# A change to a kernel

A Trainium2 kernel in Tile for eight cores. Each change is traced through the code before it is run; then its result is given, and at the end why.

## The inputs

From the reference program:

~~~python
kernel_name = 'mk_decoder_postln_d1_seqx_r8_98181a'
~~~

The reference program's inputs, by name, type and shape, before any split over the cores:

~~~text
x: bfloat16 [16, 128, 128]
ctx_1024: bfloat16 [16, 128, 128]
L0_attn_Wq: bfloat16 [128, 128]
L0_attn_bq: bfloat16 [128]
L0_attn_Wk: bfloat16 [128, 128]
L0_attn_bk: bfloat16 [128]
L0_attn_Wv: bfloat16 [128, 128]
L0_attn_bv: bfloat16 [128]
L0_attn_Wo: bfloat16 [128, 128]
L0_attn_bo: bfloat16 [128]
L0_attn_rel_k: bfloat16 [41, 8]
L0_attn_rel_v: bfloat16 [41, 8]
L0_xattn_Wq: bfloat16 [128, 128]
L0_xattn_bq: bfloat16 [128]
L0_xattn_Wk: bfloat16 [128, 128]
L0_xattn_bk: bfloat16 [128]
L0_xattn_Wv: bfloat16 [128, 128]
L0_xattn_bv: bfloat16 [128]
L0_xattn_Wo: bfloat16 [128, 128]
L0_xattn_bo: bfloat16 [128]
L0_ffn_router_w: bfloat16 [128, 8]
L0_ffn_router_b: bfloat16 [8]
L0_ffn_sw1: bfloat16 [128, 256]
L0_ffn_sb1: bfloat16 [256]
L0_ffn_sw2: bfloat16 [256, 128]
L0_ffn_sb2: bfloat16 [128]
L0_ffn_rw1: bfloat16 [8, 128, 256]
L0_ffn_rb1: bfloat16 [8, 256]
L0_ffn_rw2: bfloat16 [8, 256, 128]
L0_ffn_rb2: bfloat16 [8, 128]
~~~

## The kernel

This version passes the check below.

~~~python
import concourse.bass as bass
from concourse import mybir
BF = mybir.dt.bfloat16
F32 = mybir.dt.float32
I32 = mybir.dt.int32
ACTF = mybir.ActivationFunctionType
ALU = mybir.AluOpType
EN = mybir.EngineType
WARM = {'xT_p': 8, 'WTv_p': 1, 'x1T_p_1': 1, 'r2_0': 1, 'lg_1': 1, 'y_1': 1}
EPS = 1e-5
SCALE = 8.0 ** -0.5
ALL = [list(range(8))]
def input_shard_spec():
    s = (("core_a", "core_b", "hbm"), None, None)
    return {"x": s, "ctx_1024": s}
def V(t, p0, np_, off, dims):
    pst = t.ap[0][0]
    return bass.AP(t.tensor, t.offset + p0 * pst + off, [[pst, np_]] + [list(d) for d in dims])
def kernel(tc, ins, outs):
    nc = tc.nc
    out = outs[0][:, :, :]
    g_ = lambda k: ins[k][tuple(slice(None) for _ in ins[k].shape)]
    A = "L0_attn_"
    X = "L0_xattn_"
    FF = "L0_ffn_"
    sb = tc.alloc_tile_pool(name="sb", bufs=1)
    dr = tc.alloc_tile_pool(name="dr", bufs=1, space=bass.MemoryType.DRAM)
    psp = tc.alloc_tile_pool(name="ps", bufs=1, space=bass.MemoryType.PSUM)
    def st(shape, dt, name):
        return sb.tile(shape, dt, name=name)
    def mm(o, lhsT, rhs, start, stop):
        nc.tensor.matmul(o, lhsT=lhsT, rhs=rhs, start=start, stop=stop, skip_group_check=True)
    ones = st([128, 512], BF, "ones")
    def ps(shape, dt, bank, name):
        t = psp.tile([128, 512], F32, offset=bank * 2048, name=name)
        for _ in range(WARM.get(name, 0)):
            mm(t[:], ones[:, 0:128], ones[:], True, True)
        v = t[:] if dt == F32 else t[:].bitcast(dt)
        n = 1
        for k in shape[1:]:
            n *= k
        v = v[0:shape[0], 0:n]
        if len(shape) > 2:
            names = "abcd"[:len(shape) - 1]
            v = v.rearrange(f"p ({' '.join(names)}) -> p {' '.join(names)}", **dict(zip(names, shape[1:])))
        return v
    sy, gp, ve, sc = nc.sync, nc.gpsimd, nc.vector, nc.scalar
    AX = mybir.AxisListType.X
    col = lambda k: g_(k).rearrange("(n o) -> n o", o=1)
    bc = lambda k: g_(k).rearrange("(o n) -> o n", o=1).to_broadcast([128, g_(k).shape[0]])
    xt = st([128, 2, 128], BF, "xt")
    ctxt = st([128, 2, 128], BF, "ctxt")
    W = st([128, 8, 128], BF, "W")
    bcol = st([128, 4], BF, "bcol")
    bbc = st([128, 4, 128], BF, "bbc")
    relk_in = st([41, 8], BF, "relk_in")
    V2 = st([128, 128, 9], BF, "V2")
    rw_in = st([128, 8], BF, "rw_in")
    rbb_in = st([128, 8], BF, "rbb_in")
    rw = st([128, 8], BF, "rw")
    rbb = st([128, 8], BF, "rbb")
    b1p = st([128, 128], BF, "b1p")
    rb2p = st([128, 128], BF, "rb2p")
    w1 = st([128, 9, 256], BF, "w1")
    w2 = st([128, 9, 2, 128], BF, "w2")
    relv = dr.tile([255, 9], BF, name="relv")
    rv = g_(A + "rel_v")
    ident = st([128, 128], BF, "ident")
    m16 = st([128, 16], F32, "m16")
    M16 = st([128, 16, 64], BF, "M16")
    m4 = st([128, 4], F32, "m4")
    mj = st([128, 4], F32, "mj")
    mb = st([128, 2], F32, "mb")
    mneg = st([128, 128], BF, "mneg")
    vx = st([128, 2, 16, 9], BF, "vx")
    vS = st([128, 2, 16, 9], BF, "vS")
    wgtP = [st([128, 128], BF, f"wgtP{u}") for u in range(2)]
    def prologue_loads():
        ve.memset(ones[:], 1.0)
        gp.memset(ident[:], 1.0)
        gp.affine_select(out=ident[:], in_=ident[:], pattern=[[-1, 128]], compare_op=ALU.is_equal,
                         fill=0.0, base=0, channel_multiplier=1)
        gp.memset(m16[:], 1.0)
        gp.affine_select(out=m16[:], in_=m16[:], pattern=[[-8, 16]], compare_op=ALU.is_ge,
                         fill=0.0, base=0, channel_multiplier=1)
        gp.affine_select(out=m16[:], in_=m16[:], pattern=[[8, 16]], compare_op=ALU.is_ge,
                         fill=0.0, base=7, channel_multiplier=-1)
        sy.dma_start(out=xt[:], in_=g_("x").rearrange("b q e -> q b e"))
        sc.dma_start(out=W[:, 0, :], in_=g_(A + "Wq"))
        sy.dma_start(out=W[:, 1, :], in_=g_(A + "Wk"))
        sc.dma_start(out=relk_in[:], in_=g_(A + "rel_k"))
        sy.dma_start(out=bcol[:, 0:1], in_=col(A + "bq"))
        sy.dma_start(out=bcol[:, 1:2], in_=col(A + "bk"))
        sy.dma_start(out=W[:, 2, :], in_=g_(A + "Wv"))
        sy.dma_start(out=W[:, 3, :], in_=g_(A + "Wo"))
        gp.dma_start(out=relv[107:148, 0:8], in_=rv)
        gp.dma_start(out=relv[0:107, 0:8], in_=rv[0:1, :].to_broadcast([107, 8]))
        gp.dma_start(out=relv[148:255, 0:8], in_=rv[40:41, :].to_broadcast([107, 8]))
        gp.dma_start(out=relv[:, 8:9].rearrange("r o -> o r"), in_=ones[0:1, 0:255])
        sy.dma_start(out=bbc[:, 0, :], in_=bc(A + "bv"))
        sy.dma_start(out=ctxt[:], in_=g_("ctx_1024").rearrange("b q e -> q b e"))
        sy.dma_start(out=W[:, 5, :], in_=g_(X + "Wk"))
        sy.dma_start(out=W[:, 6, :], in_=g_(X + "Wv"))
        sy.dma_start(out=W[:, 4, :], in_=g_(X + "Wq"))
        sy.dma_start(out=W[:, 7, :], in_=g_(X + "Wo"))
        ve.tensor_copy(out=M16[:], in_=V(m16, 0, 128, 0, [[1, 16], [0, 64]]))
        ve.tensor_reduce(out=m4[:], in_=m16[:].rearrange("p (a i) -> p i a", i=4), axis=AX, op=ALU.add)
        for s in range(4):
            ve.tensor_reduce(out=mj[:, s:s + 1], in_=m16[:, 4 * (3 - s):4 * (3 - s) + 4], axis=AX, op=ALU.add)
        ve.tensor_reduce(out=mb[:], in_=m16[:].rearrange("p (a b c) -> p b a c", b=2, c=2),
                         axis=mybir.AxisListType.XY, op=ALU.add)
        gp.memset(b1p[:], 0.0)
        gp.memset(rb2p[:], 0.0)
        gp.memset(mneg[:], 0.0)
        gp.affine_select(out=mneg[:], in_=mneg[:], pattern=[[1, 128]], compare_op=ALU.is_ge,
                         fill=-1e30, base=0, channel_multiplier=-1)
    def late_loads():
        gp.memset(vS[:], 1.0)
        gp.dma_start(out=bbc[:, 1, :], in_=bc(A + "bo"))
        gp.dma_start(out=bcol[:, 2:3], in_=col(X + "bq"))
        gp.dma_start(out=bcol[:, 3:4], in_=col(X + "bk"))
        gp.dma_start(out=bbc[:, 2, :], in_=bc(X + "bv"))
        gp.dma_start(out=bbc[:, 3, :], in_=bc(X + "bo"))
        gp.memset(vx[:], 1.0)
        for u in range(2):
            gp.memset(wgtP[u][:], 0.0)
            gp.memset(wgtP[u][:, 8:9], 1.0)
        sy.dma_start(out=rw_in[:], in_=g_(FF + "router_w"))
        sy.dma_start(out=rbb_in[:], in_=bc(FF + "router_b"))
        gp.tensor_scalar(out=rw[:], in0=rw_in[:], scalar1=0.5, scalar2=None, op0=ALU.mult)
        gp.tensor_scalar(out=rbb[:], in0=rbb_in[:], scalar1=0.5, scalar2=None, op0=ALU.mult)
        sy.dma_start(out=b1p[0:16, :], in_=g_(FF + "rb1").rearrange("e (c n) -> (e c) n", c=2))
        sy.dma_start(out=b1p[16:18, :], in_=g_(FF + "sb1").rearrange("(c n) -> c n", c=2))
        sy.dma_start(out=rb2p[0:8, :], in_=g_(FF + "rb2"))
        sy.dma_start(out=rb2p[8:9, :], in_=g_(FF + "sb2").rearrange("(o n) -> o n", o=1))
        sy.dma_start(out=V2[:].rearrange("k q d -> k (q d)"),
                     in_=bass.AP(relv.tensor, relv.offset, [[9, 128], [1, 128 * 9]]))
        sy.dma_start(out=w1[:, 8, :], in_=g_(FF + "sw1"))
        rw1 = g_(FF + "rw1").rearrange("e d h -> d e h")
        rw2 = g_(FF + "rw2").rearrange("e (c h) d -> h e c d", c=2)
        for k in range(2):
            s_ = slice(4 * k, 4 * k + 4)
            sy.dma_start(out=w1[:, s_, :], in_=rw1[:, s_, :])
        sy.dma_start(out=w2[:, 8, :, :], in_=g_(FF + "sw2").rearrange("(c h) d -> h c d", c=2))
        for e in range(8):
            sy.dma_start(out=w2[:, e, :, :], in_=rw2[:, e])
    xT = st([128, 2, 128], BF, "xT")
    WT = st([128, 8, 128], BF, "WT")
    relk = st([41, 16, 8], BF, "relk")
    relp = st([128, 256], BF, "relp")
    kS = st([128, 2, 128], BF, "kS")
    qT = st([128, 2, 2, 64], BF, "qT")
    qB = st([128, 2, 16, 2, 64], BF, "qB")
    q_p = [None, None]
    def proj_self():
        xT_p = ps([128, 2, 128], BF, 0, "xT_p")
        for b in range(2):
            nc.tensor.transpose(xT_p[:, b, :], xt[:, b, :], ident[:])
        ve.tensor_copy(out=xT[:], in_=xT_p[:])
        WTa_p = ps([128, 2, 128], BF, 1, "WTa_p")
        for i in range(2):
            nc.tensor.transpose(WTa_p[:, i, :], W[:, i, :], ident[:])
            sc.copy(out=WT[:, i, :], in_=WTa_p[:, i, :])
        ve.tensor_copy(out=relk[:], in_=V(relk_in, 0, 41, 0, [[0, 16], [1, 8]]))
        for u in range(2):
            q_p[u] = ps([128, 2, 64], F32, 4 + u, f"q_p{u}")
            mm(q_p[u][:], WT[:, 0, :], xT[:, :, 64 * u:64 * u + 64], True, True)
        k_p = ps([128, 2, 128], F32, 6, "k_p")
        mm(k_p[:].rearrange("p b q -> p (b q)"), WT[:, 1, :], xT[:].rearrange("e b q -> e (b q)"), True, True)
        relp_p = ps([128, 41], F32, 2, "relp_p")
        mm(relp_p[:], relk[:].rearrange("r h d -> r (h d)"), ident[0:41, 0:41], True, True)
        sc.activation(kS[:], k_p[:], ACTF.Identity, bias=bcol[:, 1:2])
        sc.copy(out=relp[:, 107:148], in_=relp_p[:])
        gp.tensor_copy(out=relp[:, 0:107], in_=relp[:, 107:108].to_broadcast([128, 107]))
        gp.tensor_copy(out=relp[:, 148:256], in_=relp[:, 147:148].to_broadcast([128, 108]))
        for u in range(2):
            ve.tensor_scalar(out=qT[:, u], in0=q_p[u][:], scalar1=bcol[:, 0:1], scalar2=None, op0=ALU.add)
            for i in range(2):
                ve.tensor_tensor(out=V(qB, 0, 128, 2048 * u + 32 * i, [[128, 16], [64, 2], [1, 32]]),
                                 in0=V(qT, 0, 128, 128 * u + 32 * i, [[0, 16], [64, 2], [1, 32]]),
                                 in1=V(M16, 0, 128, 32 * i, [[64, 16], [0, 2], [1, 32]]), op=ALU.mult)
    def prep_v_T():
        t = ps([128, 2, 128], BF, 6, "WTv_p")
        for i in range(2):
            nc.tensor.transpose(t[:, i, :], W[:, 2 + i, :], ident[:])
        sc.copy(out=WT[:, 2:4, :], in_=t[:])
    def prep_v():
        v_p = ps([128, 2, 128], F32, 7, "v_p")
        for b in range(2):
            mm(v_p[:, b, :], xT[:, b, :], WT[:, 2, :], b == 0, True)
        ve.tensor_tensor(out=vS[:, :, :, 0:8], in0=v_p[:].rearrange("p b (h d) -> p b h d", d=8),
                         in1=V(bbc, 0, 128, 0, [[0, 2], [8, 16], [1, 8]]), op=ALU.add)
    WoR = st([128, 8, 8, 16], BF, "WoR")
    Wo2 = st([128, 8, 2, 128], BF, "Wo2")
    def prep_wo_a():
        sc.copy(out=WoR[:], in_=V(W, 0, 128, 3 * 128, [[1, 8], [0, 8], [8, 16]]))
    def prep_wo_b():
        t = ps([128, 8, 128], BF, 6, "Wo2_p")
        for d in range(8):
            nc.tensor.transpose(t[:, d, :], WoR[:, d].rearrange("p a h -> p (a h)"), ident[:])
        for b in range(2):
            ve.tensor_scalar(out=Wo2[:, :, b, :], in0=t[:], scalar1=mb[:, b:b + 1], scalar2=None, op0=ALU.mult)
    ctxT = st([128, 2, 128], BF, "ctxT")
    kX = st([128, 2, 128], BF, "kX")
    def prep_x_a():
        t = ps([128, 6, 128], BF, 4, "WTx_p")
        for b in range(2):
            nc.tensor.transpose(t[:, b, :], ctxt[:, b, :], ident[:])
        for i in (1, 2, 0, 3):
            nc.tensor.transpose(t[:, 2 + i, :], W[:, 4 + i, :], ident[:])
        sc.copy(out=ctxT[:], in_=t[:, 0:2])
        sc.copy(out=WT[:, 4:8, :], in_=t[:, 2:6])
    def prep_x_b():
        t2 = ps([128, 2, 2, 128], F32, 5, "kvx_p")
        mm(t2[:, 0].rearrange("p b q -> p (b q)"), WT[:, 5, :], ctxT[:].rearrange("e b q -> e (b q)"), True, True)
        mm(t2[:, 1], ident[:], V(bbc, 0, 128, 256, [[0, 2], [1, 128]]), False, False)
        for b in range(2):
            mm(t2[:, 1, b, :], ctxT[:, b, :], WT[:, 6, :], False, True)
        sc.activation(kX[:], t2[:, 0], ACTF.Identity, bias=bcol[:, 3:4])
        sc.copy(out=vx[:, :, :, 0:8], in_=t2[:, 1].rearrange("p b (h d) -> p b h d", d=8))
    class Unit:
        def __init__(s, u, sfx=""):
            s.u, s.sfx, s.b0 = u, sfx + str(u), 4 * u
            s.P = s.st([128, 64, 32], BF, "P")
        def st(s, shape, dt, name):
            return st(shape, dt, name + "_" + s.sfx)
        def ps(s, shape, dt, k, name):
            return ps(shape, dt, s.b0 + k, name + "_" + s.sfx)
        def scores(s, j):
            u = s.u
            S = s.ps([128, 16, 32], F32, j, f"S{j}")
            for b in range(2):
                mm(V(S, 0, 128, 16 * b, [[1, 16], [32, 16]]), kS[:, b, :], qB[:, u, :, b, 16 * j:16 * j + 16], b == 0, False)
            for qq in range(16):
                q = 64 * u + 16 * j + qq
                mm(S[:, qq, :], relp[:, 127 - q:255 - q], V(qB, 0, 128, 2048 * u + 16 * j + qq, [[64, 2], [128, 16]]),
                   False, qq == 15)
            sc.activation(s.P[:, 16 * j:16 * j + 16, :], S[:], ACTF.Exp, scale=SCALE)
        def rel_mm(s, k):
            if k == 0:
                s.B = [s.ps([128, 8, 4, 9], F32, i, f"B{i}") for i in range(2)]
            for g in range(8):
                mm(s.B[k][:, g], s.P[:, 32 * k + 4 * g:32 * k + 4 * g + 4, :].rearrange("k q m -> k (q m)"),
                   V(V2, 0, 128, 9 * (124 - 64 * s.u - 32 * k - 4 * g), [[1, 36]]), g == 0, True)
        def rel_norm(s):
            rB = s.st([128, 16], F32, "rB")
            s.Bn = s.st([128, 64, 8], BF, "Bn")
            rm = s.st([128, 4, 16], F32, "rm")
            for k in range(2):
                ve.reciprocal(out=rB[:, 8 * k:8 * k + 8], in_=s.B[k][:, :, 0, 8])
                yield
            ve.tensor_tensor(out=rm[:], in0=V(rB, 0, 128, 0, [[0, 4], [1, 16]]),
                             in1=V(mj, 0, 128, 0, [[1, 4], [0, 16]]), op=ALU.mult)
            yield
            for k in range(2):
                ve.tensor_tensor(out=V(s.Bn, 0, 128, 256 * k + 24, [[-8, 4], [32, 8], [1, 8]]),
                                 in0=V(s.B[k], 0, 128, 0, [[9, 4], [36, 8], [1, 8]]),
                                 in1=V(rm, 0, 128, 8 * k, [[16, 4], [1, 8], [0, 8]]), op=ALU.mult)
                yield
        def val_mm(s):
            s.O = s.ps([128, 16, 2, 9], F32, 2, "O")
            for h in range(16):
                mm(s.O[:, h], V(s.P, 0, 128, h, [[16, 128]]), vS[:, :, h, :], h == 0, h == 15)
        def norm(s, O, tag):
            rO = s.st([128, 16], F32, "rO" + tag)
            ve.reciprocal(out=rO[:], in_=O[:, :, 0, 8])
            yield
            s.On = s.st([128, 2, 16, 8], BF, "On" + tag)
            ve.tensor_tensor(out=s.On[:], in0=V(O, 0, 128, 0, [[9, 2], [18, 16], [1, 8]]),
                             in1=V(rO, 0, 128, 0, [[0, 2], [1, 16], [0, 8]]), op=ALU.mult)
            yield
        def r1_pre(s):
            u = s.u
            s.r = s.ps([128, 128], F32, 3, "r1")
            mm(s.r[:], ident[:], bbc[:, 1, :], True, False)
            for b in range(2):
                mm(s.r[64 * b:64 * b + 64], xT[:, b, 64 * u:64 * u + 64], ident[:], False, False)
        def r1_rel(s):
            for d in range(8):
                for b in range(2):
                    mm(s.r[64 * b:64 * b + 64], V(s.Bn, 0, 128, d, [[8, 64]]), Wo2[:, d, b, :], False, False)
        def onT(s, bank, tag, eng):
            t = s.ps([128, 2, 128], BF, bank, "OT_p" + tag)
            for b in range(2):
                nc.tensor.transpose(t[:, b], s.On[:, b].rearrange("p h d -> p (h d)"), ident[:])
            s.OT = s.st([128, 2, 64], BF, "OT" + tag)
            eng(out=s.OT[:], in_=V(t, 0, 128, 0, [[129, 2], [2, 64]]))
            yield
        def r_out(s, w):
            mm(s.r[:], s.OT[:].rearrange("p b q -> p (b q)"), WT[:, w, :], False, True)
        def ln(s, dst, tag):
            r = s.r
            stats = s.st([128, 6], F32, "st" + tag)
            mv = s.st([128, 2], F32, "mv" + tag)
            ve.bn_stats(out=stats[:], in_=r[:])
            yield
            ve.bn_aggr(out=mv[:], in_=stats[:])
            yield
            vv = s.st([128, 1], F32, "ve" + tag)
            w = s.st([128, 1], F32, "w" + tag)
            a = s.st([128, 1], F32, "a" + tag)
            ve.tensor_scalar(out=vv[:], in0=mv[:, 1:2], scalar1=EPS, scalar2=64.0 / 9.0, op0=ALU.add, op1=ALU.mult)
            yield
            ve.tensor_scalar(out=w[:].bitcast(I32), in0=vv[:].bitcast(I32), scalar1=-0.5, scalar2=float(0x5F3759DF),
                             op0=ALU.mult, op1=ALU.add)
            yield
            ve.scalar_tensor_tensor(out=a[:], in0=w[:], scalar=vv[:], in1=w[:], op0=ALU.mult, op1=ALU.mult)
            yield
            ve.scalar_tensor_tensor(out=a[:], in0=a[:], scalar=-10.0 / 3.0, in1=a[:], op0=ALU.add, op1=ALU.mult)
            yield
            ve.scalar_tensor_tensor(out=a[:], in0=a[:], scalar=5.0, in1=w[:], op0=ALU.add, op1=ALU.mult)
            yield
            ve.tensor_scalar(out=dst, in0=r[:], scalar1=mv[:, 0:1], scalar2=a[:], op0=ALU.subtract, op1=ALU.mult)
            yield
        def ln1(s):
            s.x1 = s.st([128, 128], BF, "x1")
            return s.ln(s.x1[:], "a")
        def x1_T(s):
            t = s.ps([128, 128], BF, 2, "x1T_p")
            nc.tensor.transpose(t[:], s.x1[:], ident[:])
            s.x1T = s.st([128, 128], BF, "x1T")
            ve.tensor_copy(out=s.x1T[:], in_=t[:])
        def xq(s):
            qp = s.ps([128, 128], F32, 2, "xq_p")
            mm(qp[:], WT[:, 4, :], s.x1T[:], True, True)
            s.qX = s.st([128, 4, 128], BF, "qX")
            ve.scalar_tensor_tensor(out=s.qX[:], in0=V(qp, 0, 128, 0, [[0, 4], [1, 128]]), scalar=bcol[:, 2:3],
                                    in1=V(m4, 0, 128, 0, [[1, 4], [0, 128]]), op0=ALU.add, op1=ALU.mult)
        def xmask(s, gs):
            if 0 in gs:
                s.XS = {}
            for g in gs:
                s.XS[g] = s.ps([128, 2, 4, 64], F32, g, f"XS{g}")
                mm(s.XS[g][:], ident[:], V(mneg, 0, 128, 64 * s.u, [[0, 8], [1, 64]]), True, False)
        def xs(s, gs):
            for g in gs:
                pr = slice(32 * g, 32 * g + 32)
                for b in range(2):
                    mm(s.XS[g][:, b], kX[pr, b, :], s.qX[pr, :, 64 * b:64 * b + 64], False, b == 1)
        def xexp(s, gs):
            if 0 in gs:
                s.PX = s.st([128, 4, 4, 64, 2], BF, "PX")
            for g in gs:
                sc.activation(V(s.PX, 0, 128, 512 * g, [[1, 2], [128, 4], [2, 64]]), s.XS[g][:], ACTF.Exp, scale=SCALE)
        def xo(s, gs):
            if 0 in gs:
                s.XO = s.ps([128, 16, 2, 9], F32, 0, "XO")
            for g in gs:
                for h in range(4 * g, 4 * g + 4):
                    mm(s.XO[:, h], s.PX[:, g, h % 4].rearrange("k q b -> k (q b)"), vx[:, :, h, :], h == 0, False)
        def r2_pre(s):
            s.r = s.ps([128, 128], F32, 2, "r2")
            mm(s.r[:], ident[:], bbc[:, 3, :], True, False)
            mm(s.r[:], ident[:], s.x1[:], False, False)
        def ln2(s):
            s.x2 = s.st([128, 128], BF, "x2")
            return s.ln(s.x2[:], "b")
        def x2_T(s):
            t = s.ps([128, 128], BF, 3, "x2T_p")
            nc.tensor.transpose(t[:], s.x2[:], ident[:])
            s.x2T = s.st([128, 128], BF, "x2T")
            ve.tensor_copy(out=s.x2T[:], in_=t[:])
        def router_mm(s):
            s.lg = s.ps([128, 8], F32, 3, "lg")
            mm(s.lg[:], s.x2T[:], rw[:], True, False)
            mm(s.lg[:], ident[:], rbb[:], False, True)
        def router1(s):
            s.m8 = s.st([128, 8], F32, "m8")
            ve.max(out=s.m8[:], in_=s.lg[:])
            s.mk = s.st([128, 8], F32, "mk")
            ve.tensor_scalar(out=s.mk[:], in0=s.lg[:], scalar1=s.m8[:, 1:2], scalar2=None, op0=ALU.is_ge)
            s.th = s.st([128, 8], F32, "th")
            sc.activation(s.th[:], s.lg[:], ACTF.Tanh, scale=-1.0, bias=s.m8[:, 0:1])
        def router2(s):
            th, mk = s.th, s.mk
            om = s.st([128, 8], F32, "om")
            ve.tensor_scalar(out=om[:], in0=th[:], scalar1=-1.0, scalar2=-1.0, op0=ALU.mult, op1=ALU.add)
            yield
            ve.reciprocal(out=om[:], in_=om[:])
            yield
            ex = s.st([128, 8], F32, "ex")
            sm = s.st([128, 1], F32, "sm")
            ve.scalar_tensor_tensor(out=ex[:], in0=th[:], scalar=-1.0, in1=om[:], op0=ALU.add, op1=ALU.mult,
                                    accum_out=sm[:])
            yield
            ve.reciprocal(out=sm[:], in_=sm[:])
            yield
            ve.scalar_tensor_tensor(out=wgtP[s.u][:, 0:8], in0=ex[:], scalar=sm[:], in1=mk[:], op0=ALU.mult, op1=ALU.mult)
            yield
        def wb_mm(s):
            s.wb = s.ps([128, 8, 128], BF, 2, "wb_p")
            w = wgtP[s.u]
            for e in range(8):
                nc.tensor.transpose(s.wb[:, e, :], w[:, e:e + 1].to_broadcast([128, 128]), ident[:])
            wT_p = s.ps([128, 128], BF, 3, "wT_p")
            nc.tensor.transpose(wT_p[:], w[:], ident[:])
            s.wT = s.st([128, 128], BF, "wT")
            ve.tensor_copy(out=s.wT[:], in_=wT_p[:])
        CH = [[16, 17, 0, 1], [2, 3, 4, 5], [6, 7, 8, 9], [10, 11, 12, 13], [14, 15]]
        def h_bias(s, k):
            c = s.CH[k]
            if k == 0:
                s.h = [None] * 5
                s.G = s.st([128, 18, 128], BF, "G")
                s.Gs = s.st([128, 16, 128], BF, "Gs")
            s.h[k] = s.ps([128, 4, 128], F32, k % 2, f"h{k}")
            if k == 0:
                mm(s.h[k][:, 0:2], b1p[:], V(ident, 0, 128, 16, [[1, 2], [0, 128]]), True, False)
                mm(s.h[k][:, 2:4], b1p[:], V(ident, 0, 128, 0, [[1, 2], [0, 128]]), False, False)
            else:
                mm(s.h[k][:, 0:len(c)], b1p[:], V(ident, 0, 128, c[0], [[1, len(c)], [0, 128]]), True, False)
        def h_mm(s, k):
            c = s.CH[k]
            for i, n in enumerate(c):
                mm(s.h[k][:, i, :], w1[:, n // 2, 128 * (n % 2):128 * (n % 2) + 128], s.x2T[:], False, i == len(c) - 1)
        def gelu(s, k):
            c = s.CH[k]
            if k == 0:
                sc.activation(s.G[:, 16:18], s.h[k][:, 0:2], ACTF.Gelu)
                sc.activation(s.G[:, 0:2], s.h[k][:, 2:4], ACTF.Gelu)
            else:
                sc.activation(s.G[:, c[0]:c[0] + len(c)], s.h[k][:, 0:len(c)], ACTF.Gelu)
        def gs(s, k):
            c = s.CH[k][2:] if k == 0 else s.CH[k]
            n, e, m = c[0], c[0] // 2, len(c) // 2
            ve.tensor_tensor(out=s.Gs[:, n:n + 2 * m].rearrange("p (e c) t -> p e c t", c=2),
                             in0=s.G[:, n:n + 2 * m].rearrange("p (e c) t -> p e c t", c=2),
                             in1=V(s.wb, 0, 128, 128 * e, [[128, m], [0, 2], [1, 128]]), op=ALU.mult)
        def y_pre(s):
            s.r = s.ps([128, 128], F32, 3, "y")
            mm(s.r[:], ident[:], s.x2[:], True, False)
            mm(s.r[:], s.wT[:], rb2p[:], False, False)
        def down(s, k):
            for n in s.CH[k]:
                e, c = divmod(n, 2)
                mm(s.r[:], (s.G if e == 8 else s.Gs)[:, n, :], w2[:, e, c, :], False, n == 15)
        def ln3(s):
            return s.ln(fin[:, s.u, :], "c")
    fin = st([128, 2, 128], BF, "fin")
    def run(*gens):
        gens = list(gens)
        while gens:
            for g in list(gens):
                try:
                    next(g)
                except StopIteration:
                    gens.remove(g)
    def act_table(func):
        t = st([128, 1], F32, "tbl")
        sc.activation(t[:], m16[:, 0:1], func)
    cp_a = lambda out, in_: sc.copy(out=out, in_=in_)
    cp_v = lambda out, in_: ve.tensor_copy(out=out, in_=in_)
    with tc.manual_schedule(engines={EN.PE, EN.Activation, EN.DVE, EN.Pool, EN.SP}):
        prologue_loads()
        proj_self()
        late_loads()
        prep_v_T()
        prep_wo_a()
        a, c = Unit(0), Unit(1)
        a.scores(0)
        a.scores(1)
        prep_v()
        a.scores(2)
        prep_wo_b()
        a.scores(3)
        c.scores(0)
        a.rel_mm(0)
        a.rel_mm(1)
        a.val_mm()
        run(a.rel_norm())
        c.scores(1)
        prep_x_a()
        a.r1_pre()
        a.r1_rel()
        run(a.norm(a.O, "a"))
        c.scores(2)
        prep_x_b()
        run(a.onT(0, "a", cp_v))
        c.scores(3)
        a.r_out(3)
        c.rel_mm(0)
        c.rel_mm(1)
        c.val_mm()
        run(a.ln1(), c.rel_norm())
        run(c.norm(c.O, "a"))
        c.r1_pre()
        a.xmask([0])
        c.r1_rel()
        a.x1_T()
        run(c.onT(0, "a", cp_v))
        a.xq()
        c.r_out(3)
        a.xmask([1, 3])
        run(c.ln1())
        a.xs([0, 1, 3])
        a.xmask([2])
        a.xs([2])
        a.xexp([0, 1, 3, 2])
        c.x1_T()
        c.xmask([0, 1])
        c.xq()
        c.xmask([3])
        a.xo([0, 1, 3])
        a.xo([2])
        c.xs([0, 1, 3])
        c.xmask([2])
        c.xs([2])
        c.xexp([0, 1, 3, 2])
        act_table(ACTF.Gelu)
        a.r2_pre()
        run(a.norm(a.XO, "b"))
        run(a.onT(1, "b", cp_v))
        a.r_out(7)
        a.h_bias(0)
        c.xo([0, 1])
        a.h_bias(1)
        c.xo([3, 2])
        c.r2_pre()
        run(a.ln2(), c.norm(c.XO, "b"))
        run(c.onT(1, "b", cp_a))
        c.r_out(7)
        c.h_bias(0)
        a.x2_T()
        a.router_mm()
        a.h_mm(0)
        a.router1()
        a.gelu(0)
        a.h_mm(1)
        a.gelu(1)
        c.h_bias(1)
        a.h_bias(2)
        a.h_mm(2)
        a.gelu(2)
        run(c.ln2(), a.router2())
        a.h_bias(3)
        a.h_mm(3)
        a.gelu(3)
        c.x2_T()
        c.router_mm()
        c.h_mm(0)
        c.router1()
        c.gelu(0)
        a.h_bias(4)
        a.h_mm(4)
        a.gelu(4)
        a.wb_mm()
        c.h_mm(1)
        c.gelu(1)
        a.y_pre()
        def a_gs():
            for k in range(5):
                a.gs(k)
                yield
        run(c.router2(), a_gs())
        c.h_bias(2)
        c.h_mm(2)
        c.gelu(2)
        a.down(0)
        a.down(1)
        c.wb_mm()
        a.down(2)
        a.down(3)
        c.h_bias(3)
        c.h_mm(3)
        c.gelu(3)
        a.down(4)
        c.h_bias(4)
        c.h_mm(4)
        c.gelu(4)
        c.y_pre()
        c.gs(0)
        c.down(0)
        c.gs(1)
        c.down(1)
        def tail():
            for k in range(2, 5):
                c.gs(k)
                c.down(k)
                yield
                yield
        run(a.ln3(), tail())
        run(c.ln3())
    every = st([128, 8, 2, 128], BF, "every")
    with tc.collective(replica_groups=ALL, shared_outs=[every[:]], sems=1) as cc:
        (recv,) = cc.sems
        cc.remote_dma_broadcast_einops(every[:].rearrange("p r u d -> p r (u d)"), fin[:].rearrange("p u d -> p (u d)"),
                                       remote_sem=recv, repeat="R p f -> S p R f")
        cc.wait_inc(recv, 16, acquire=[every[:]])
    for b in range(2):
        for u in range(2):
            eng = nc.sync if (b + u) % 2 == 0 else nc.scalar
            eng.dma_start(out=out.rearrange("(r b) (u q) d -> b u q r d", b=2, u=2)[b, u],
                          in_=every[64 * b:64 * b + 64, :, u, :])
    psp.release()
    dr.release()
    sb.release()
~~~

## The check

Each version is built for the chip and then run in the instruction-level simulator with its race detector on. The run must end, and the outputs must be finite and agree with the reference within bounds. A version can fail by a data race, a semaphore race, a deadlock, NaN or inf, wrong values, a read of memory that it has not written, or a refusal by the build. The simulator fills memory that was never written with NaN and refuses most reads of bytes that still belong to an earlier tile. Tile gives a tile its slot at its first write; tiles of one tag take their slots in the order in which the code first writes them, while other ready work may be reordered; a deadlock over slots is found when the kernel is built. The race detector takes semaphore waits and drains, with what follows from them, as order. Queue order serves between TensorE's matmuls and transposes, except in the row-tile case below; on another engine it does not order a compute instruction's write after an earlier compute instruction's read, whatever the distance. It also counts as data races, when nothing orders them, two engines on one PSUM bank and 32-partition quadrant, reads included; two matmuls from different row tiles of one tiling mode into one bank and quadrant; and two Pool instructions in which different Q7 cores both read or both write the same 16 partitions, the cores being counted from each operand's start partition. A wait on an engine's compute instruction covers its earlier compute instructions. Most reads of SBUF or PSUM bytes last written under another tensor's name are refused, padding included.

## Change 1, to the kernel above

~~~diff
--- before.py
+++ after.py
@@ -8,6 +8,7 @@
 EN = mybir.EngineType
 WARM = {'xT_p': 8, 'WTv_p': 1, 'x1T_p_1': 1, 'r2_0': 1, 'lg_1': 1, 'y_1': 1}
 EPS = 1e-5
+LO, HI = 1e-25, 1e25
 SCALE = 8.0 ** -0.5
 ALL = [list(range(8))]
 def input_shard_spec():
@@ -222,6 +223,7 @@
         def __init__(s, u, sfx=""):
             s.u, s.sfx, s.b0 = u, sfx + str(u), 4 * u
             s.P = s.st([128, 64, 32], BF, "P")
+            s.safe = bool(sfx)
         def st(s, shape, dt, name):
             return st(shape, dt, name + "_" + s.sfx)
         def ps(s, shape, dt, k, name):
@@ -235,7 +237,29 @@
                 q = 64 * u + 16 * j + qq
                 mm(S[:, qq, :], relp[:, 127 - q:255 - q], V(qB, 0, 128, 2048 * u + 16 * j + qq, [[64, 2], [128, 16]]),
                    False, qq == 15)
-            sc.activation(s.P[:, 16 * j:16 * j + 16, :], S[:], ACTF.Exp, scale=SCALE)
+            s.exp(s.P[:, 16 * j:16 * j + 16, :], S, j)
+        def exp(s, out, S, j):
+            if not s.safe:
+                sc.activation(out, S[:], ACTF.Exp, scale=SCALE)
+                return
+            n = s.n = getattr(s, "n", 0) + 1
+            Sb = s.st([128, 512], BF, f"Sb{n}")
+            Sf = V(S, 0, 128, 0, [[1, 512]])
+            ve.tensor_copy(out=Sb[:], in_=Sf)
+            t = ps([128, 4, 128], BF, (s.b0 + j + 4) % 8, f"tp{n}_" + s.sfx)
+            mx = s.st([128, 4], BF, f"mx{n}")
+            for k in range(4):
+                nc.tensor.transpose(t[:, k], Sb[:, 128 * k:128 * k + 128], ident[:])
+            ve.tensor_reduce(out=mx[:], in_=t[:], axis=AX, op=ALU.max)
+            t2 = ps([128, 4, 128], BF, (s.b0 + j + 4) % 8, f"tm{n}_" + s.sfx)
+            for k in range(4):
+                nc.tensor.transpose(t2[:, k], mx[:, k:k + 1].to_broadcast([128, 128]), ident[:])
+            mb_ = s.st([128, 512], BF, f"mb{n}")
+            ve.tensor_copy(out=mb_[:], in_=V(t2, 0, 128, 0, [[1, 512]]))
+            D = s.st([128, 512], F32, f"D{n}")
+            ve.tensor_tensor(out=D[:], in0=Sf, in1=mb_[:], op=ALU.subtract)
+            dims = [[x[0], x[1]] for x in S.ap[1:]]
+            sc.activation(out, V(D, 0, 128, 0, dims), ACTF.Exp, scale=SCALE)
         def rel_mm(s, k):
             if k == 0:
                 s.B = [s.ps([128, 8, 4, 9], F32, i, f"B{i}") for i in range(2)]
@@ -262,7 +286,8 @@
             for h in range(16):
                 mm(s.O[:, h], V(s.P, 0, 128, h, [[16, 128]]), vS[:, :, h, :], h == 0, h == 15)
         def norm(s, O, tag):
-            rO = s.st([128, 16], F32, "rO" + tag)
+            i = 2 * s.u + (tag == "b")
+            rO = s.st([128, 16], F32, "rO" + tag) if s.safe else rall[:, i]
             ve.reciprocal(out=rO[:], in_=O[:, :, 0, 8])
             yield
             s.On = s.st([128, 2, 16, 8], BF, "On" + tag)
@@ -341,7 +366,7 @@
             if 0 in gs:
                 s.PX = s.st([128, 4, 4, 64, 2], BF, "PX")
             for g in gs:
-                sc.activation(V(s.PX, 0, 128, 512 * g, [[1, 2], [128, 4], [2, 64]]), s.XS[g][:], ACTF.Exp, scale=SCALE)
+                s.exp(V(s.PX, 0, 128, 512 * g, [[1, 2], [128, 4], [2, 64]]), s.XS[g], g)
         def xo(s, gs):
             if 0 in gs:
                 s.XO = s.ps([128, 16, 2, 9], F32, 0, "XO")
@@ -437,6 +462,62 @@
         def ln3(s):
             return s.ln(fin[:, s.u, :], "c")
     fin = st([128, 2, 128], BF, "fin")
+    rall = st([128, 4, 16], F32, "rall")
+    rck = st([128, 2, 64], F32, "rck")
+    rok = st([128, 64], BF, "rok")
+    flag = st([1, 2], F32, "flag")
+    flagi = st([1, 1], I32, "flagi")
+    def check1():
+        rf = rall[:].rearrange("p a h -> p (a h)")
+        gp.tensor_scalar(out=rck[:, 0], in0=rf, scalar1=LO, scalar2=None, op0=ALU.is_ge)
+        gp.tensor_scalar(out=rck[:, 1], in0=rf, scalar1=HI, scalar2=None, op0=ALU.is_le)
+        gp.tensor_tensor(out=rok[:], in0=rck[:, 0], in1=rck[:, 1], op=ALU.mult)
+    def check2(bank):
+        t = ps([128, 64], F32, bank, "chk_p")
+        mm(t, ones[:, 0:128], rok[:], True, True)
+        return t
+    def check3(t):
+        ve.tensor_reduce(out=flag[:, 0:1], in_=t[0:1], axis=AX, op=ALU.min)
+        ve.tensor_scalar(out=flagi[:], in0=flag[:, 0:1], scalar1=127.5, scalar2=None, op0=ALU.is_ge)
+    def fallback():
+        for u in range(2):
+            s = Unit(u, "z")
+            for j in range(4):
+                s.scores(j)
+            s.rel_mm(0)
+            s.rel_mm(1)
+            s.val_mm()
+            run(s.rel_norm())
+            run(s.norm(s.O, "a"))
+            s.r1_pre()
+            s.r1_rel()
+            run(s.onT(0, "a", cp_v))
+            s.r_out(3)
+            run(s.ln1())
+            s.x1_T()
+            s.xq()
+            s.xmask([0, 1, 3, 2])
+            s.xs([0, 1, 3, 2])
+            s.xexp([0, 1, 3, 2])
+            s.xo([0, 1, 3, 2])
+            run(s.norm(s.XO, "b"))
+            s.r2_pre()
+            run(s.onT(1, "b", cp_v))
+            s.r_out(7)
+            run(s.ln2())
+            s.x2_T()
+            s.router_mm()
+            s.router1()
+            run(s.router2())
+            s.wb_mm()
+            s.y_pre()
+            for k in range(5):
+                s.h_bias(k)
+                s.h_mm(k)
+                s.gelu(k)
+                s.gs(k)
+                s.down(k)
+            run(s.ln3())
     def run(*gens):
         gens = list(gens)
         while gens:
@@ -517,6 +598,7 @@
         c.xo([3, 2])
         c.r2_pre()
         run(a.ln2(), c.norm(c.XO, "b"))
+        check1()
         run(c.onT(1, "b", cp_a))
         c.r_out(7)
         c.h_bias(0)
@@ -567,9 +649,11 @@
         c.h_bias(4)
         c.h_mm(4)
         c.gelu(4)
+        chk = check2(2)
         c.y_pre()
         c.gs(0)
         c.down(0)
+        check3(chk)
         c.gs(1)
         c.down(1)
         def tail():
@@ -579,7 +663,11 @@
                 yield
                 yield
         run(a.ln3(), tail())
-        run(c.ln3())
+        ok = nc.values_load(flagi[0:1, 0:1], engines=[EN.PE, EN.Activation, EN.DVE])
+        with tc.If(ok > 0) as cmp:
+            run(c.ln3())
+        with cmp.Else():
+            fallback()
     every = st([128, 8, 2, 128], BF, "every")
     with tc.collective(replica_groups=ALL, shared_outs=[every[:]], sems=1) as cc:
         (recv,) = cc.sems
~~~

### Trace

1. The hunks, in order.
 - `LO, HI = 1e-25, 1e25`: two immediates.
 - `Unit.__init__`: `s.safe = bool(sfx)`, False for `Unit(0)` and `Unit(1)`, True for `Unit(u, "z")`.
 - `scores` and `xexp` call `s.exp`. Its safe arm adds per call `Sb`, `mx`, `mb`, `D` in SBUF and `tp`, `tm` in PSUM bank `(b0 + j + 4) % 8`.
 - `norm`: the reciprocal goes to `rall[:, i]` when not safe, with i = 2u + (tag == "b").
 - New tiles `rall`, `rck`, `rok`, `flag`, `flagi`; functions `check1`, `check2`, `check3`, `fallback`.
 - Schedule: `check1()` after the last `norm`; `check2(2)` before `c.y_pre()`; `check3(chk)` after `c.down(0)`; then `values_load`, `tc.If` around `c.ln3`, and `Else: fallback()`.

2. The unsafe arm of `exp`. `sc.activation(out, S[:], ACTF.Exp, scale=SCALE)` receives the same `out` and tile as before: `S` with j, or `s.XS[g]` with g. `return` follows. The ordinary instruction stream for all eight exps per unit is unchanged.

3. `norm` with an AP instead of a tile. `rO = rall[:, i]` is [128, 16] with partition step 64. `rO[:]` re-slices an AP, as `s.B[k][:, :, 0, 8]` already does. `V(rO, 0, 128, 0, [[0, 2], [1, 16], [0, 8]])` takes `t.offset`, which carries 16·i, and pst 64. Index trips: `a.O` gives 0, `c.O` gives 2, `a.XO` gives 1, `c.XO` gives 3. Columns 0–63 of `rall` are each written once under one name, and all four calls come before `check1()`. No unwritten read.

4. `check1` on Pool. All operands are SBUF and 128 partitions from partition 0: `rf` [128, 64] fp32, `rck[:, 0]`, `rck[:, 1]`, `rok` bf16. Could different Q7 cores share partitions? Core k serves the same 16 partitions in all three instructions, since every operand starts at 0. Tile supplies the DVE-to-Pool wait for `rall` and the waits between the Pool instructions. 1e-25 is a normal fp32 value. Products are 0 or 1, exact in bf16.

5. `check2(2)`. Who holds bank 2? Unit a's last tile there is `wb_p_0`, read by `a.gs(0..4)` inside `run(c.router2(), a_gs())`, which is written earlier. The matmul is bf16 by bf16, K = 128, N = 64, start True, so it overwrites columns 0–63 of the new tile; `ones` and `rok` are both written. One group in the bank, so no second group's written-bits are lost.

6. `check3`. DVE reads `t[0:1]`, row 0, columns 0–63, all written by the matmul. One PSUM input; output `flag[:, 0:1]` fp32 in SBUF, so no narrow PSUM write. Each column is a sum of 128 ones, 128.0; min 128 ≥ 127.5 gives 1, stored as int32 1 in `flagi`. `flag[:, 1]` is never written and never read. Does another engine touch bank 2 during the read? No later PE write goes there on the main path.

7. Is the flag really 1 on ordinary inputs? `rall` holds reciprocals of sums of exponentials. A causal row has at least its diagonal key, so the sum is positive; a value outside 1e-25..1e25 would need a summed logit of about 57 in magnitude. The main path's reciprocals are the passing ones, so the normal branch is expected.

8. The branch. `values_load` puts the value on PE, Activation and DVE. Does a body use an engine without it? Then: `c.ln3` is DVE only. Else: `mm` and transposes on PE, `sc.activation`, `ve.*`; `onT` gets `cp_v`. No `gp`, no `sy`, no DMA in `fallback`. The three engines cover both bodies. `fin` is read after the join by the collective; half 0 is written by `a.ln3` before the If and half 1 inside it. Tile owns these semaphores.

9. SBUF space, because `fallback` is built even if not taken. Bytes per partition, small tiles rounded to 32.
 - Shared tiles to `kX`: 41,440; `fin` and `every` 4,608; `tbl` and the new tiles 992. Together 47,040.
 - One unit: P 4096, rB 64, Bn 1024, rm 256, rO 128, On 1024, OT 512, three ln sets 480, x1 and x1T 512, qX 1024, PX 4096, x2 and x2T 512, router 192, wT 256, G 4608, Gs 4096 = 22,880. Four units: 91,520.
 - Safe exps: 8 × (1024 + 1024 + 2048 + 32) = 33,024 per unit, 66,048 for two.
 - Total 204,608 against about 208 KiB. The margin is about 8,200 bytes; the main units no longer take `rO`, which adds a little.

10. Operand shapes in the safe arm. `Sf` is 512 fp32 flat; XS is 2·4·64 = 512 as well. Each transpose is [128, 128] bf16 into a bf16 view; four of them fill 512 bf16, 1 KiB, within one bank. The broadcast column `mx[:, k:k + 1].to_broadcast([128, 128])` has the form `wb_mm` uses. `D` subtracts with one PSUM input and one SBUF input, legal on DVE. `dims` for S is [[32, 16], [1, 32]], for XS [[256, 2], [64, 4], [1, 64]], matching packed `D` and the outputs. `mx` is a bf16 max reduction: does a low-precision check fire? A maximum selects a bf16 value and accumulates nothing, so it is exact; whether the builder nevertheless objects is not shown. This remains a small doubt.

11. PSUM slots in `fallback`, u = 0. S0–S3 in 0–3 with temporaries in 4–7; B0/B1 in 0/1, O in 2, r1 in 3 after S3's subtract; OT in 0 after `rel_norm`; x1T and xq in 2; XS 0, 1, 3, 2 after r1 was consumed by `ln1`; XO in 0 after XS0's exp; OT in 1, r2 in 2; x2T and lg in 3; wb in 2, wT then y in 3; h in 0/1. Each is read before its successor's first write in code order, so no slot cycle appears. For u = 1 the temporaries fall in 0–3, after u = 0 ends.

12. One cross-branch slot: `y_1` in bank 7 is last read by `c.ln3` in the If, and `tp4_z0` takes bank 7 in the Else. The If body is traced first, so the release precedes the new first write in the trace, and only one body runs. How the builder merges release waits over branches is not printed; no line shows a cycle.

13. Names. `_z0` and `_z1` suffixes differ from `_0` and `_1`; n runs 1–8, so `Sb1`..`Sb8` are distinct. `run`, `fin`, `rall` and `ones` are bound before the first call. `wgtP` columns 8 onward keep their values from `late_loads`, and only 0–7 are rewritten.

14. Weighing. The riskiest new access is DVE's read of bank 2 feeding the branch value, closed by `mm(t, ones[:, 0:128], rok[:], True, True)` and the finished `a_gs`. The remaining doubts are build-time: the bf16 max reduction and the If inside the manual schedule. No printed line leads to a failure, so the forecast is a pass.

Verdict before the run: it passes the check (chance of passing: 72 in 100).

### Result

The version deadlocked.

~~~text
concourse.bass_interp.DeadlockException: Deadlock detected!
Tile tp4_z0_1144 (needed by I-1146, InstMatmult from kernel.py::252) is waiting for a slot of tag 'offset=14336 bytes=2048 bufs=1 align_bytes=32' of pool 'ps' (bufs=1); all of that tag's slots are held by y_1_947.
If the tiles on a line above must be live at the same time, raise bufs= for their tag or give some of them another tag.
If tiles on the same bytes must be live at the same time, give one of them other bytes, for example with offset= or a larger ring window.
Core 0, ins I-1147, InstMatmult from kernel.py::252 deadlocked waiting for instruction I-1146, InstMatmult from kernel.py::252 to start in instruction I-1147
Core 0, ins I-1148, InstMatmult from kernel.py::252 deadlocked waiting for instruction I-1147, InstMatmult from kernel.py::252 to start in instruction I-1148
Core 0, ins I-1150, InstTensorReduce from kernel.py::253 deadlocked waiting for instruction I-1146, InstMatmult from kernel.py::252 to complete in instruction I-1150
Core 0, ins I-1150, InstTensorReduce from kernel.py::253 deadlocked waiting for instruction I-1148, InstMatmult from kernel.py::252 to complete in instruction I-1150
Core 0, ins I-1150, InstTensorReduce from kernel.py::253 deadlocked waiting for instruction I-1149, Inst
~~~

## Trying a fix

The message says that `tp4_z0`, needed by transpose I-1146, waits for offset 14336, bank 7, held by `y_1`. I-1147 and I-1148 queue behind it, and reduction I-1150 waits for the transposes; the list is cut there. In `fallback`, the fourth `exp` has b0 = 0 and j = 3, so its bank is (0 + 3 + 4) % 8 = 7. `c.y_pre()` put `y_1` there, and its last readers, in `run(c.ln3())`, were moved under `tc.If(ok > 0)`. Likely the slot's release stays behind those readers, which are in the arm that excludes the Else; step 12 took trace order as enough. The repair must end `y_1` before the branch. Moving `c.ln3` ahead does that; another bank would not, since a fallback reuses all eight.

~~~diff
--- before.py
+++ after.py
@@ -664,8 +664,7 @@
                 yield
         run(a.ln3(), tail())
+        run(c.ln3())
         ok = nc.values_load(flagi[0:1, 0:1], engines=[EN.PE, EN.Activation, EN.DVE])
-        with tc.If(ok > 0) as cmp:
-            run(c.ln3())
-        with cmp.Else():
+        with tc.If(ok < 1):
             fallback()
     every = st([128, 8, 2, 128], BF, "every")
~~~

All readers of `y_1` now precede the branch, so bank 7 is free for `tp4_z0`. Banks 4, 5 and 6 have no reader inside an arm either. `flagi` is 0 or 1, so `ok < 1` is the old Else; the fallback rewrites both halves of `fin`. Space is unchanged. The scheduler had not reached the rest of the fallback or the collective after the join, so a second hidden fault is the main risk. Chance of passing: 82 in 100.

The patched version passed the check.

The pass bears out that the readers of `y_1` in one arm kept bank 7 from `tp4_z0` in the other; where the release fell stays a guess, and the patched version was not run on a chip. The printed result does not show whether the body of the fallback ran. The patch cures the fault. It gives up the conditional `c.ln3`, whose result the fallback overwrites. "The repair must end `y_1` before the branch" and "another bank would not" are false as general claims: `tp` and `tm` in banks 4 and 5, with b0 = 0 for both fallback units, would leave bank 7 alone.

## Why change 1 failed

The deciding rule is Tile's: a tile's release depends on all its accessors, and a bank placed by offset passes to its next tile only after that release. A reader in one arm of a tile written before the branch therefore cannot free the bank for a first write in the alternative arm. Before the change, `run(c.ln3())` stood in straight line and no later tile used bank 7.

On a chip. The build stops while the instructions are being ordered, so no program exists and nothing reaches a chip.

The trace in hindsight. Step 12 went wrong. It named the right pair, then closed it with "The If body is traced first, so the release precedes the new first write in the trace". That assumes that a release tied to one arm serves the other. Likewise "only one body runs" does not free the bank, since the release depends on all accessors of `y_1`.

Step 11's "no slot cycle appears" followed only the fallback's tiles among themselves and left out `y_1`, the one PSUM tile still awaiting a reader at the branch. With b0 = 4, the second fallback unit would have asked for bank 7 as well, for S3, r1 and y. Step 14's "No printed line leads to a failure" rests on these two steps and falls with them: the bank formula of `tp` and the `y` line of `y_pre` are both printed.

Step 5 lists `h` among unit a's later tiles, yet `a.h_bias(4)` comes before `a.wb_mm()`; its conclusion that bank 2 is free is not touched by this. Step 9's space total recounts to 204,608 and holds. The bf16 maximum and the If inside the manual schedule, the two doubts of step 14, both stand in the patched version, which passed, so neither was a fault.

To carry over. When a change puts a read of an earlier tile inside one arm of a branch, check that the other arm does not first-write a tile that needs that tile's slot.
